# A change to a kernel

A Trainium2 kernel in Tile. Each change is traced through the code before it is run; then its result is given, and at the end why.

## The inputs

From the reference program:

~~~python
kernel_name = 'mk_sandwich_d1_jaxref_r4_19b08c'
~~~

The reference program's inputs, by name, type and shape:

~~~text
L0_attn_x: float32 [1, 2048, 512]
L0_attn_Wq: float32 [512, 512]
L0_attn_Wk: float32 [512, 512]
L0_attn_Wv: float32 [512, 512]
L0_attn_Wo: float32 [512, 512]
L0_attn_Wbeta: float32 [512, 16]
L0_attn_ln_w: float32 [16, 32]
L0_attn_ln_b: float32 [16, 32]
L0_attn_Wg1: float32 [512, 32]
L0_attn_Wg2: float32 [32, 512]
L0_attn_norm_w: float32 [512]
L0_ffn_gate_w: float32 [512, 1536]
L0_ffn_up_w: float32 [512, 1536]
L0_ffn_down_w: float32 [1536, 512]
L0_ffn_gate_scale: float32 [1536]
L0_ffn_up_scale: float32 [1536]
L0_ffn_down_scale: float32 [512]
~~~

## The kernel

This version passes the check below. Parts that the changes do not touch are left out, as marked.

~~~python
from contextlib import ExitStack
import numpy as np
import concourse.bass as bass
import concourse.tile as tile
from concourse import mybir
from concourse._compat import with_exitstack
F32 = mybir.dt.float32
F32R = mybir.dt.float32r
I32 = mybir.dt.int32
AF = mybir.ActivationFunctionType
ALU = mybir.AluOpType
AX = mybir.AxisListType
P = 128
T = 2048
D = 512
NH, DH, CH = 16, 32, 16
NF = 12
NB = T // P
NC = P // CH
NHALF = 4
FB = 512
_CONST = [("ident", 128), ("causal", 128), ("bsel", 16)]
_PARAM = [
    ("lw", 64), ("lb", 64), ("lwt", 4), ("lbt", 4), ("nwt", 4), ("gs", NF), ("us", NF), ("ds", D),
]
SW = 33
def _columns(spec):
    at, out = 0, {}
    for name, n in spec:
        out[name] = (at, at + n)
        at += n
    return out, at
def _constants():
    r = np.arange(P)
    v = {}
    v["ident"] = r[:, None] == r[None, :]
    v["causal"] = r[:, None] <= r[None, :]
    v["bsel"] = r[:, None] == 32 + np.arange(NH)[None, :]
    return np.concatenate([np.asarray(v[n], np.float32).reshape(P, w) for n, w in _CONST], axis=1)
HOP, SIDE_HOP, LOAD = 0.12, 0.5, 3.5
R_W = 1.0
R_PRE, R_SCO, R_POST = 0.0, 0.2, 0.9
class Event:
    def __init__(self):
        self.at = None
    def set(self, at):
        self.at = at
class Slots:
    def __init__(self, n):
        self.free = [0.0] * n
    def put(self, at):
        self.free.append(at)
class Sched:
    SLACK = {"PE": 0.3, "DVE": 0.1, "ACT": 0.1, "POOL": 0.0, "SP": 0.0}
    def __init__(self):
        self.engine = {"PE": 0.0, "DVE": 0.0, "ACT": 0.0, "POOL": 0.0, "SP": 0.0}
        self.tasks = []
        self.table = None
        self.now = 0.0
    def add(self, gen, rank, chain=False):
        task = dict(gen=gen, rank=rank, ready=self.now, last=None, chain=chain, need=None)
        self.tasks.append(task)
        self._advance(task, None)
    def _advance(self, task, value):
        try:
            task["req"] = task["gen"].send(value)
        except StopIteration:
            self.tasks.remove(task)
    def _settle(self):
        again = True
        while again:
            again = False
            for task in sorted(self.tasks, key=lambda t: t["rank"]):
                kind = task["req"][0]
                if kind == "wait" and task["req"][1].at is not None:
                    task["ready"] = max(task["ready"], task["req"][1].at)
                    task["last"] = None
# ... lines 78 to 94 left out
    def _us(self, task):
        us, table = task["req"][2], task["req"][5]
        return us + (1.28 if table not in (None, self.table) else 0.0)
    def _start(self, task):
        eng = task["req"][1]
        hop = 0.0 if task["last"] in (None, eng) else HOP if task["chain"] else SIDE_HOP
        return max(self.engine[eng], task["ready"] + hop)
    def run(self):
        while True:
            self._settle()
            ops = [t for t in self.tasks if t["req"][0] == "op"]
            if not ops:
                assert not self.tasks, [t["gen"].__name__ for t in self.tasks]
                return
            need = {}
            for t in ops:
                if t["chain"]:
                    at = self._start(t)
                    need[t["req"][1]] = at
                    for eng, after in (t["req"][3] or {}).items():
                        need.setdefault(eng, at + after)
            best = None
            for eng in self.engine:
                mine = [(self._start(t), t) for t in ops if t["req"][1] == eng]
                fit = [
                    (s, t) for s, t in mine
                    if t["chain"] or eng not in need or s + self._us(t) <= need[eng] + self.SLACK[eng]
                ]
                if not fit:
                    continue
                first = min(s for s, _ in fit)
                s, t = min(((s, t) for s, t in fit if s <= first + 1e-9), key=lambda x: x[1]["rank"])
                if best is None or s < best[0]:
                    best = (s, t)
            s, t = best
            eng, dur = t["req"][1], self._us(t)
            self.table = t["req"][5] or self.table
            self.engine[eng] = s + dur
            self.now = max(self.now, s)
            t["ready"] = s + dur + t["req"][4]
            t["last"] = eng
            self._advance(t, t["ready"])
def op(eng, us, need=None, late=0.0, table=None):
    return ("op", eng, us, need, late, table)
@with_exitstack
# ... lines 140 to 155 left out
):
    nc = tc.nc
    PSUM = bass.MemoryType.PSUM
    tt, ts, stt = nc.vector.tensor_tensor, nc.vector.tensor_scalar, nc.vector.scalar_tensor_tensor
    gtt, act, dma = nc.gpsimd.tensor_tensor, nc.scalar.activation, nc.sync.dma_start
    const = ctx.enter_context(tc.tile_pool(name="const", bufs=1))
    small = ctx.enter_context(tc.tile_pool(name="small", bufs=4))
    dram = ctx.enter_context(tc.tile_pool(name="dram", bufs=1, space=bass.MemoryType.DRAM))
    def rsqrt(src, shape, scale, eps, pool, tag):
        xs = pool.tile(shape, F32, tag=tag + "x", name=tag + "x")
        ts(xs, src, scale, eps, ALU.mult, ALU.add)
        yi = pool.tile(shape, I32, tag=tag + "i", name=tag + "i")
        ts(yi, xs.bitcast(I32), 1, None, ALU.logical_shift_right)
        ts(yi, yi, -1.0, 1597463007.0, ALU.mult, ALU.add)
        y = yi.bitcast(F32)
        for n in range(3):
            t = pool.tile(shape, F32, tag=tag + "t", name=tag + "t")
            tt(t, xs, y, ALU.mult)
            stt(t, t, -0.5, y, ALU.mult, ALU.mult)
            z = pool.tile(shape, F32, tag=tag + f"y{n % 2}", name=tag + f"y{n}")
            stt(z, t, 1.5, y, ALU.add, ALU.mult)
            y = z
        return y
    eps5 = const.tile([P, 1], F32, tag="eps5", name="eps5")
    nc.vector.memset(eps5, 1e-5)
    eps6 = const.tile([P, 1], F32, tag="eps6", name="eps6")
    nc.vector.memset(eps6, 1e-6)
    cap = const.tile([P, 1], F32, tag="cap", name="cap")
    nc.vector.memset(cap, -(2.0**109) * 448.0**2)
    xa = const.tile([P, NB, D], F32, tag="xa", name="xa")
    xr = x.rearrange("o (n p) d -> p (o n) d", p=P)
    outr = out.rearrange("o (n p) d -> p (o n) d", p=P)
# ... lines 188 to 190 left out
    cs = const.tile([P, cn], F32, tag="cs", name="cs")
    nc.scalar.dma_start(cs, cst)
    ps = const.tile([P, pn], F32, tag="ps", name="ps")
    nc.gpsimd.dma_start(ps, prm)
    def C(name):
        return cs[:, ccol[name][0] : ccol[name][1]]
    def V(name):
        return ps[:, pcol[name][0] : pcol[name][1]]
    ident, causal, bsel = C("ident"), C("causal"), C("bsel")
    nwt, gsc, usc, dsc = V("nwt"), V("gs"), V("us"), V("ds")
    w8d = [dram.tile([P, 3, D], F32, tag=f"w8d{f}", name=f"w8d{f}") for f in range(NF)]
    with ExitStack() as st1:
        w1 = st1.enter_context(tc.tile_pool(name="w1", bufs=1))
        b2 = st1.enter_context(tc.tile_pool(name="b2", bufs=2))
        b1 = st1.enter_context(tc.tile_pool(name="b1", bufs=1))
        sc = st1.enter_context(tc.tile_pool(name="sc", bufs=2))
        state = st1.enter_context(tc.tile_pool(name="state", bufs=3))
        p_kh = st1.enter_context(tc.tile_pool(name="p_kh", bufs=1, space=PSUM))
        p_up = st1.enter_context(tc.tile_pool(name="p_up", bufs=1, space=PSUM))
        p_gen = st1.enter_context(tc.tile_pool(name="p_gen", bufs=5, space=PSUM))
        def load_w(src, name):
            t = w1.tile([P, 4, D], F32, tag=name, name=name)
            dma(t, src.rearrange("(k p) n -> p k n", p=P))
            return t
        wk_s = load_w(wk, "wk_s")
        wv_s = load_w(wv, "wv_s")
        wgb_s = w1.tile([P, 4, P], F32, tag="wgb_s", name="wgb_s")
        nc.scalar.dma_start(wgb_s, wgb.rearrange("(k p) n -> p k n", p=P))
        wg2_s = w1.tile([P, D], F32, tag="wg2_s", name="wg2_s")
        nc.scalar.dma_start(wg2_s, wg2)
        wq_s = load_w(wq, "wq_s")
        dma(xa[:, 1:2, :], xr[:, 1:2, :])
        wo_s = load_w(wo, "wo_s")
        for n in range(2, NB, 2):
            dma(xa[:, n : n + 2, :], xr[:, n : n + 2, :])
        lwb = w1.tile([P, D], F32, tag="lwb", name="lwb")
        lbb = w1.tile([P, D], F32, tag="lbb", name="lbb")
# ... lines 228 to 232 left out
        wbb = w1.tile([P, D], F32, tag="wbb", name="wbb")
# ... lines 234 to 238 left out
        for n in range(2):
            t = w1.tile([P, NC, 4, 64], F32, tag=f"kb{n}", name=f"kb{n}")
            nc.gpsimd.memset(t, 0.0)
            kbs.append(t)
            t = w1.tile([P, NHALF, 2, P], F32, tag=f"kr{n}", name=f"kr{n}")
            nc.gpsimd.memset(t, 0.0)
            krs.append(t)
            t = w1.tile([P, NHALF, 2, 3, SW], F32, tag=f"row{n}", name=f"row{n}")
# ... lines 247 to 250 left out
            t = w1.tile([P, NHALF, 6, 2], F32, tag=f"z{n}", name=f"z{n}")
            nc.vector.memset(t, -float(DH))
            zs.append(t)
            t = w1.tile([P, 2, 5, SW], F32, tag=f"e{n}", name=f"e{n}")
# ... lines 255 to 257 left out
        nums = p_kh.tile([P, D], F32, tag="kh", name="kh")
        kh = nums[:, 0 : 2 * DH].rearrange("p (r e) -> p r e", r=2)
        ups = p_up.tile([P, 2, D], F32, tag="up", name="up")
        up = ups[:, :, 0 : 2 * DH]
        sched = Sched()
        gen, tables = Slots(5), Slots(1)
        ready = [Event() for _ in range(NB)]
# ... lines 265 to 270 left out
        done = [Event() for _ in range(NB)]
        made = [Event() for _ in range(NB)]
        front = [Event() for _ in range(NB)]
        kr_in = [Event() for _ in range(2 * NB)]
        data = [{n: Event() for n in ("last_ot", "stored", "scored", "beta", "qt_in")} for _ in range(NB)]
        kc_d = [dram.tile([P, D], F32, tag=f"kc_d{n}", name=f"kc_d{n}") for n in range(2)]
        tg_d = [dram.tile([P, NH, SW], F32, tag=f"tg_d{n}", name=f"tg_d{n}") for n in range(2)]
        vb_d = [dram.tile([P, D], F32, tag=f"vb_d{n}", name=f"vb_d{n}") for n in range(2)]
        heads = [P, NH, DH]
        def by_head(ap):
            return ap.rearrange("p (h e) -> p h e", e=DH)
        def over(ap):
            return ap.unsqueeze(2).to_broadcast(heads)
        def head_rsqrt(src, scale, tag):
            yield op("ACT", 0.65)
            sq = b2.tile([P, D], F32, tag="sq", name="sq")
            act(sq, src, AF.Square)
            yield op("DVE", 0.73)
            ss = small.tile([P, NH], F32, tag=tag + "s", name="ss")
            nc.vector.tensor_reduce(ss, by_head(sq), AX.X, ALU.add)
            yield ("take", tables, 1)
            end = yield op("ACT", 0.3, table="sqrt")
            z = small.tile([P, NH], F32, tag=tag + "z", name="z")
            act(z, ss, AF.Sqrt, bias=eps6, scale=scale)
            tables.put(end)
            yield op("DVE", 0.28)
            r = small.tile([P, NH], F32, tag=tag + "r", name="r")
            nc.vector.reciprocal(r, z)
            return r
        def norm_row(src, tag):
            yield op("DVE", 0.73)
            st = small.tile([P, 6], F32, tag=tag + "st", name="st")
            nc.vector.bn_stats(st, src)
            yield op("DVE", 0.18)
            mv = small.tile([P, 2], F32, tag=tag + "mv", name="mv")
            nc.vector.bn_aggr(mv, st)
            yield ("take", tables, 1)
            end = yield op("ACT", 0.3, table="sqrt")
            z = small.tile([P, 1], F32, tag=tag + "z", name="z")
            act(z, mv[:, 1:2], AF.Sqrt, bias=eps5)
            tables.put(end)
            yield op("DVE", 0.4)
            r = small.tile([P, 1], F32, tag=tag + "r", name="r")
            nc.vector.reciprocal(r, z)
            nb = small.tile([P, 1], F32, tag=tag + "nb", name="nb")
            stt(nb, mv[:, 0:1], -1.0, r, ALU.mult, ALU.mult)
            return r, nb
        def turned(src, dst):
            yield ("take", gen, 1)
            yield op("PE", 0.6)
            pt = p_gen.tile([P, 4, P], F32, tag="gen", name="pt")
            for k in range(4):
                nc.tensor.transpose(pt[:, k, :], src[:, k * P : (k + 1) * P], ident)
            if dst is not None:
                end = yield op("ACT", 0.65)
                nc.scalar.copy(dst, pt)
                gen.put(end)
            return pt
        def product(lhs, rhs, name):
            yield ("take", gen, 1)
            pp = None
            for k in range(4):
                yield op("PE", 1.0)
                if pp is None:
                    pp = p_gen.tile([P, D], F32, tag="gen", name=name)
                nc.tensor.matmul(pp, lhsT=lhs[:, k, :], rhs=rhs[:, k, :], start=(k == 0), stop=(k == 3))
            return pp
        def pre(b):
            d = data[b]
            if b >= 1:
                yield ("wait", front[b - 1])
            if b >= 2:
                yield ("wait", made[b - 2])
            r, nb = yield from norm_row(xa[:, b, :], "x")
            yield op("ACT", 0.65)
            xn = b1.tile([P, D], F32, tag="xn", name="xn")
            act(xn, xa[:, b, :], AF.Identity, bias=nb, scale=r)
            xt = b2.tile([P, 4, P], F32, tag="xt", name="xt")
# ... lines 349 to 355 left out
            kn = b2.tile([P, D], F32, tag="kn", name="kn")
# ... lines 357 to 369 left out
            if b >= 2:
                yield ("wait", begun[b - 1])
                yield ("wait", at_in[b - 2])
            pt = yield from turned(kn, None)
            yield op("ACT", 0.65)
            kt = b2.tile([P, 4, P], F32, tag="kt", name="kt")
# ... lines 376 to 385 left out
            ready[b].set(end)
            yield ("wait", d["stored"])
            yield ("wait", d["scored"])
            made[b].set(end)
        def load_kr(b, half, stored):
            yield ("wait", stored)
            n = 2 * b + half
            if n >= 2:
                yield ("wait", half_out[n - 2])
            src = kc_d[b % 2].rearrange("(c n i) (r q e) -> q n c (i r) e", c=CH, n=2, r=2, q=8)
            dst = krs[n % 2].rearrange("p i r k -> p (i r) k")
            for q in range(8):
                t = yield op("SP", 0.6)
                sl, at = slice(CH * q, CH * q + CH), 32 * (q % 4)
                dma(dst[sl, :, at : at + DH], src[q, half])
            kr_in[n].set(t + LOAD)
        def pre_v(b, xt, got_k):
            d = data[b]
            pv = yield from product(xt, wv_s, "pv")
            if b:
                yield ("wait", data[b - 1]["stored"])
            end = yield op("ACT", 0.65)
            u = b1.tile([P, D], F32, tag="u", name="u")
            nc.scalar.copy(u, pv)
            gen.put(end)
            yield ("wait", got_k)
            yield op("POOL", 1.35)
            gtt(u, u, d["kn"], ALU.subtract)
# ... lines 414 to 418 left out
            m = small.tile([P, NH], F32, tag="tm", name="tm")
# ... lines 420 to 423 left out
            tg = b1.tile([P, NH, SW], F32, tag="tg", name="tg")
            gtt(tg[:, :, 0:DH], by_head(u), over(m), ALU.subtract)
            yield ("wait", d["beta"])
            yield op("ACT", 0.3)
            act(tg[:, :, DH], d["sb"], AF.Copy, scale=-2.0)
# ... lines 429 to 433 left out
            for half in range(2):
                sched.add(load_rows(b, half), rank=b + R_PRE - 1)
        def load_rows(b, half):
            n = 2 * b + half
            if n >= 2:
                yield ("wait", half_out[n - 2])
            row = rows[n % 2]
            t = yield op("SP", 0.6)
            src = tg_d[b % 2].rearrange("(n c i) (r q) e -> n q (c i r) e", c=CH, n=2, r=2)
            dma(row.rearrange("p i r s e -> p (i r) s e")[:, :, 2, :], src[half])
            yield ("at", t + LOAD)
            t = yield op("POOL", 0.2)
            nc.gpsimd.tensor_copy(zs[n % 2][:, :, 4, :], row[:, :, :, 2, DH])
            half_in[n].set(t)
        def pre_sig(b, xt):
# ... lines 449 to 451 left out
            for k in range(4):
                yield op("PE", 0.28)
                if pg is None:
                    pg = p_gen.tile([P, P], F32, tag="gen", name="pg")
                nc.tensor.matmul(pg, lhsT=wgb_s[:, k, :], rhs=xt[:, k, :], start=(k == 0), stop=(k == 3))
            end = yield op("ACT", 0.3)
            gb = b1.tile([P, P], F32, tag="gb", name="gb")
            nc.scalar.copy(gb, pg)
            gen.put(end)
            if b >= 1:
                yield ("wait", data[b - 1]["scored"])
            if b >= 3:
                yield ("wait", done[b - 3])
            yield ("take", gen, 3)
            yield op("PE", 0.28)
            pb = p_gen.tile([P, NH], F32, tag="gen", name="pb")
            nc.tensor.matmul(pb, lhsT=gb, rhs=bsel, start=True, stop=True)
            yield op("PE", 1.0)
            pgt = p_gen.tile([P, D], F32, tag="gen", name="pgt")
            nc.tensor.matmul(pgt, lhsT=gb, rhs=wg2_s, start=True, stop=True)
            pq = None
            for k in range(4):
                yield op("PE", 1.0)
                if pq is None:
                    pq = p_gen.tile([P, D], F32, tag="gen", name="pq")
                nc.tensor.matmul(pq, lhsT=xt[:, k, :], rhs=wq_s[:, k, :], start=(k == 0), stop=(k == 3))
            front[b].set(sched.now)
            sb = b2.tile([P, NH], F32, tag="sb", name="sb")
            sg = b2.tile([P, D], F32, tag="sg", name="sg", bufs=3)
            sq = b1.tile([P, D], F32, tag="sgq", name="sgq")
# ... lines 482 to 492 left out
            act(small.tile([P, 1], F32, tag="back", name="back"), eps6, AF.Sqrt)
# ... lines 494 to 499 left out
            q = b2.tile([P, D], F32, tag="q", name="q", bufs=3)
            tt(q, pq, sq, ALU.mult)
            gen.put(end)
            qt = b2.tile([P, 4, P], F32, tag="qt", name="qt", bufs=3)
# ... lines 504 to 510 left out
        def scores(b):
            d = data[b]
            yield ("wait", ready[b])
            yield ("wait", d["qt_in"])
            if b:
                yield ("wait", at_out[b - 1])
            at = b1.tile([P, NH, P], F32, tag="at", name="at")
            yield ("take", gen, 4)
            pa = []
            for g in range(4):
                yield op("PE", 0.5)
                for h in range(4):
                    sl = slice(32 * h, 32 * h + 32)
                    if g == 0:
                        pa.append(p_gen.tile([P, 4, P], F32, tag="gen", name="pa"))
                    nc.tensor.matmul(
                        pa[h][:, g, :], lhsT=d["kt"][sl, g, :], rhs=d["qt"][sl, g, :], start=True, stop=True,
                    )
            for h in range(4):
                end = yield op("ACT", 0.65)
                view = at[:, h : NH : 4, :]
                nc.scalar.copy(view, pa[h])
                gen.put(end)
                sched.add(mask(b, view, h), rank=b + R_SCO)
            d["at"] = at
        def mask(b, view, h):
            t = yield op("POOL", 1.35)
            gtt(view, view, causal.unsqueeze(1).to_broadcast([P, 4, P]), ALU.mult)
            if h == 3:
                at_in[b].set(t)
        def post(b):
            d = data[b]
            if b:
                yield ("wait", at_out[b - 1])
            if b > 1:
                yield ("wait", done[b - 2])
            yield ("wait", vb_out[b])
            yield ("wait", at_in[b])
            yield op("SP", 0.5, late=LOAD)
            vbt = b1.tile([P, D], F32, tag="vbt", name="vbt")
# ... lines 551 to 553 left out
            for g in range(4):
                yield op("PE", 0.4)
                if qh is None:
                    qh = p_gen.tile([P, 4, P], F32, tag="gen", name="qh")
# ... lines 558 to 572 left out
            oh = b2.tile([P, 4, P], F32, tag="oh", name="oh", bufs=1)
# ... lines 574 to 577 left out
            r = yield from head_rsqrt(pt, 1.0 / DH, "q")
            end = yield op("DVE", 0.75)
            o = b2.tile([P, D], F32, tag="o", name="o")
# ... lines 581 to 588 left out
            r = yield from head_rsqrt(o, 1.0 / DH, "o")
            yield op("POOL", 1.35)
            gtt(by_head(o), by_head(o), over(r), ALU.mult)
            if b:
                yield ("wait", d["last_ot"])
            ot = b1.tile([P, 4, P], F32, tag="ot", name="ot")
            yield from turned(o, ot)
# ... lines 596 to 598 left out
            r, nb = yield from norm_row(po, "y")
            if b:
                yield ("wait", done[b - 1])
            end = yield op("ACT", 0.65)
            y = b1.tile([P, D], F32, tag="y", name="y")
# ... lines 604 to 629 left out
        def chain():
            ops = chain_ops()
            S = state.tile([P, 4, DH], F32, tag="S0", name="S0")
            nc.vector.memset(S, 0.0)
            full = [P, 2, DH]
            for b in range(NB):
                yield ("wait", ready[b])
                if b >= 2:
                    yield ("wait", at_out[b - 2])
                for i in range(NC):
                    n, ii = 2 * b + i // NHALF, i % NHALF
# ... lines 641 to 649 left out
                    if ii == 0:
                        yield ("wait", half_in[n])
                    e = es[i % 2]
                    yield next(step)
# ... lines 654 to 659 left out
                    sd = small.tile([P, 2], F32, tag="sd", name="sd")
# ... lines 661 to 668 left out
                    k1 = small.tile([P, 2, 2], F32, tag="k1", name="k1")
# ... lines 670 to 676 left out
                    k2 = small.tile([P, 2, 2], F32, tag="k2", name="k2")
                    tt(k2, y[:, 0:4:3, :], sd.unsqueeze(1).to_broadcast([P, 2, 2]), ALU.mult)
                    yield next(step)
                    k3 = small.tile([P, 2], F32, tag="k3", name="k3")
                    stt(k3, y[:, 2, :], -1.0, k2[:, 0, :], ALU.mult, ALU.subtract)
                    t4 = yield next(step)
                    k4 = small.tile([P, 2], F32, tag="k4", name="k4")
# ... lines 684 to 689 left out
                    vb = sc.tile([P, 2, DH], F32, tag="vb", name="vb", bufs=3)
# ... lines 691 to 693 left out
                    if ii == 0:
                        yield ("wait", kr_in[n])
                    t = yield next(step)
                    for r in range(2):
# ... lines 698 to 706 left out
                    S2 = state.tile([P, 4, DH], F32, tag="S0" if i == NC - 1 else "S", name="S")
# ... lines 708 to 711 left out
                    S = S2
        def give(b, i, vb):
            yield op("SP", 0.6, late=2.5)
            dst = vb_d[b % 2].rearrange("(n c) (r q e) -> n q c r e", c=CH, r=2, q=8)
            dma(dst[i], vb)
            if i == NC - 1:
                vb_out[b].set(sched.engine["SP"] + LOAD - 1.0)
        rawp = st1.enter_context(tc.tile_pool(name="raw", bufs=2))
        rnd = st1.enter_context(tc.tile_pool(name="rnd", bufs=2))
        def weights():
            yield ("wait", begun[0])
            for f in range(NF):
                cols = slice(f * P, (f + 1) * P)
                yield ("rank", 1.3 * f + R_W)
                for part in range(3):
                    yield op("SP", 0.5, late=LOAD + 1.0)
                    raw = rawp.tile([P, D], F32, tag="raw", name=f"raw{f}_{part}")
                    if part < 2:
                        src = (gate_w, up_w)[part][:, cols].rearrange("(k p) n -> p k n", p=P)
                        dma(raw.rearrange("p (k n) -> p k n", k=4), src)
                    else:
                        dma(raw, down_w[cols, :])
                    yield op("DVE", 0.6)
                    m = rnd.tile([P, D], F32, tag="m", name="m")
                    ts(m.bitcast(I32), raw.bitcast(I32), 0x7F800000, None, ALU.bitwise_and)
                    yield op("DVE", 0.6)
                    ts(m, m, 2.0**-6, 1.5 * 2.0**20, ALU.max, ALU.mult)
                    yield op("POOL", 1.35)
                    v = raw
                    gtt(v, raw, m, ALU.add)
                    yield op("POOL", 1.35)
                    gtt(v, v, m, ALU.subtract)
                    yield op("ACT", 0.65)
                    act(m, v, AF.Square)
                    yield op("ACT", 0.65)
                    act(m, m, AF.Relu, bias=cap, scale=2.0**109)
                    yield op("ACT", 0.65)
                    act(m, m, AF.Copy, scale=2.0**100)
                    yield op("DVE", 0.73)
                    w = rnd.tile([P, D], F32R, tag="w", name="w", bufs=1)
                    stt(w, m, 0.0, v, ALU.mult, ALU.add)
                    yield op("SP", 0.5, late=2.5)
                    dma(w8d[f][:, part, :], w.bitcast(F32))
        with tc.manual_schedule():
# ... lines 756 to 761 left out
            sched.run()
    small2 = ctx.enter_context(tc.tile_pool(name="small2", bufs=4))
    w8p = ctx.enter_context(tc.tile_pool(name="w8", bufs=1))
    fb = ctx.enter_context(tc.tile_pool(name="fb", bufs=2))
    ft = ctx.enter_context(tc.tile_pool(name="ft", bufs=2))
    p_gu = ctx.enter_context(tc.tile_pool(name="p_gu", bufs=4, space=PSUM))
    p_acc = ctx.enter_context(tc.tile_pool(name="p_acc", bufs=4, space=PSUM))
    w8 = []
    for tb in range(T // FB):
        nt = FB // P
        xh = fb.tile([P, 4, FB], F32R, tag="xh", name=f"xh_{tb}")
        xl = fb.tile([P, 4, FB], F32R, tag="xl", name=f"xl_{tb}")
        st = small2.tile([P, nt, 6], F32, tag="st2", name="st2")
        mv = small2.tile([P, nt, 2], F32, tag="mv2", name="mv2")
        for s in range(nt):
            nc.vector.bn_stats(st[:, s, :], xa[:, tb * nt + s, :])
            nc.vector.bn_aggr(mv[:, s, :], st[:, s, :])
        rs = rsqrt(mv[:, :, 1], [P, nt], 1.0, 1e-5, small2, "r2")
        for s in range(nt):
            xn = ft.tile([P, D], F32, tag="xn2", name="xn2")
            ts(xn, xa[:, tb * nt + s, :], mv[:, s, 0:1], rs[:, s : s + 1], ALU.subtract, ALU.mult)
            pt = p_gu.tile([P, 4, P], F32, tag="gu", name="pt2")
            for k in range(4):
                nc.tensor.transpose(pt[:, k, :], xn[:, k * P : (k + 1) * P], ident)
            cut = slice(s * P, (s + 1) * P)
            nc.scalar.copy(xh[:, :, cut], pt)
            tt(xl[:, :, cut], pt, xh[:, :, cut].bitcast(F32), ALU.subtract)
        acc = [p_acc.tile([P, D], F32, tag="acc", name=f"acc{tb}_{s}") for s in range(nt)]
        for f in range(NF):
            if tb == 0:
                w8.append(w8p.tile([P, 3, D], F32R, tag=f"w8_{f}", name=f"w8_{f}"))
                dma(w8[f].bitcast(F32), w8d[f])
            w = w8[f]
            both = []
            for half in range(2):
                pp = p_gu.tile([P, FB], F32, tag="gu", name="gu")
                for k in range(4):
                    for i, part in enumerate((xh, xl)):
                        nc.tensor.matmul(
                            pp, lhsT=w[:, half, k * P : (k + 1) * P], rhs=part[:, k, :],
                            start=(k == 0 and i == 0), stop=(k == 3 and i == 1),
                        )
                both.append(pp)
            pg, pu = both
            sg = ft.tile([P, FB], F32, tag="sg2", name="sg2")
            nc.scalar.activation(sg, pg, AF.Sigmoid, scale=gsc[:, f : f + 1])
            stt(sg, pg, gsc[:, f : f + 1], sg, ALU.mult, ALU.mult)
            h = sg
            stt(h, pu, usc[:, f : f + 1], sg, ALU.mult, ALU.mult)
            hh = ft.tile([P, FB], F32R, tag="hh", name="hh")
            nc.scalar.copy(hh, h)
            hl = ft.tile([P, FB], F32R, tag="hl", name="hl")
            tt(hl, h, hh.bitcast(F32), ALU.subtract)
            for s in range(nt):
                for i, part in enumerate((hh, hl)):
                    nc.tensor.matmul(
                        acc[s], lhsT=part[:, s * P : (s + 1) * P], rhs=w[:, 2, :],
                        start=(f == 0 and i == 0), stop=(f == NF - 1 and i == 1),
                    )
        for s in range(nt):
            y = ft.tile([P, D], F32, tag="y", name="y")
            tt(y, acc[s], dsc, ALU.mult)
            st = small2.tile([P, 6], F32, tag="st3", name="st3")
            mv = small2.tile([P, 2], F32, tag="mv3", name="mv3")
            nc.vector.bn_stats(st, y)
            nc.vector.bn_aggr(mv, st)
            rs = rsqrt(mv[:, 1:2], [P, 1], 1.0, 1e-5, small2, "r3")
            ts(y, y, mv[:, 0:1], rs, ALU.subtract, ALU.mult)
            nc.gpsimd.tensor_tensor(y, y, xa[:, tb * nt + s, :], ALU.add)
            nc.sync.dma_start(outr[:, tb * nt + s, :], y)
def kernel(**inputs):
    import concourse.bacc as _bacc
    from concourse.bass_utils import run_bass_kernel_spmd as _run
    a = {k: np.asarray(v) for k, v in inputs.items()}
    def rows_jhc(v):
        v = v.reshape(2, 2, 4, 1, DH).transpose(1, 2, 3, 0, 4)
        return np.broadcast_to(v, (2, 4, CH, 2, DH)).reshape(P, 2 * DH)
    def rows_hd(v):
        return v.reshape(4, P).T
    wgb = np.zeros((D, P), np.float32)
    wgb[:, 0:32] = a["L0_attn_Wg1"]
    wgb[:, 32:48] = a["L0_attn_Wbeta"]
    wg2 = np.zeros((P, D), np.float32)
    wg2[0:32, :] = a["L0_attn_Wg2"]
    prm = np.concatenate(
        [
            rows_jhc(a["L0_attn_ln_w"]),
            rows_jhc(a["L0_attn_ln_b"]),
            rows_hd(a["L0_attn_ln_w"]),
            rows_hd(a["L0_attn_ln_b"]),
            rows_hd(a["L0_attn_norm_w"]),
            a["L0_ffn_gate_scale"].reshape(NF, P).T,
            a["L0_ffn_up_scale"].reshape(NF, P).T,
            np.broadcast_to(a["L0_ffn_down_scale"], (P, D)),
        ],
        axis=1,
    )
    ins = {
        "x": a["L0_attn_x"],
        "wq": a["L0_attn_Wq"],
        "wk": a["L0_attn_Wk"],
        "wv": a["L0_attn_Wv"],
        "wo": a["L0_attn_Wo"],
        "wgb": wgb,
        "wg2": wg2,
        "gate_w": a["L0_ffn_gate_w"],
        "up_w": a["L0_ffn_up_w"],
        "down_w": a["L0_ffn_down_w"],
        "cst": _constants(),
        "prm": prm,
    }
    nc = _bacc.Bacc("TRN2", target_bir_lowering=False, num_devices=1)
    arrays, args = {}, []
    for name, v in ins.items():
        v = np.ascontiguousarray(v)
        arrays[f"in_{name}_dram"] = v
        args.append(
            nc.dram_tensor(f"in_{name}_dram", v.shape, mybir.dt.from_np(v.dtype), kind="ExternalInput").ap()
        )
    args.append(nc.dram_tensor("out_0_dram", (1, T, D), F32, kind="ExternalOutput").ap())
    with tile.TileContext(nc, schedule_with_timeline_sim=True) as tc:
        kernel_body(tc, *args)
    r = _run(nc, [arrays], core_ids=[0])
    return r.results[0]["out_0_dram"]
~~~

## The check

Each version is built for the chip and then run in the instruction-level simulator with its race detector on. The run must end, and the outputs must be finite and agree with the reference within bounds. A version can fail by a data race, a semaphore race, a deadlock, NaN or inf, wrong values, a read of memory that it has not written, or a refusal by the build. The simulator fills memory that was never written with NaN and refuses most reads of bytes that still belong to an earlier tile. Tile gives a tile its slot at its first write; tiles of one tag take their slots in the order in which the code first writes them, while other ready work may be reordered; a deadlock over slots is found when the kernel is built.

## Change 1, to the kernel above

~~~diff
--- before.py
+++ after.py
@@ -38,6 +38,7 @@
     v["bsel"] = r[:, None] == 32 + np.arange(NH)[None, :]
     return np.concatenate([np.asarray(v[n], np.float32).reshape(P, w) for n, w in _CONST], axis=1)
 HOP, SIDE_HOP, LOAD = 0.12, 0.5, 3.5
+HB, TAIL = 5, 4
 R_W = 1.0
 R_PRE, R_SCO, R_POST = 0.0, 0.2, 0.9
 class Event:
@@ -199,17 +200,21 @@
     ident, causal, bsel = C("ident"), C("causal"), C("bsel")
     nwt, gsc, usc, dsc = V("nwt"), V("gs"), V("us"), V("ds")
     w8d = [dram.tile([P, 3, D], F32, tag=f"w8d{f}", name=f"w8d{f}") for f in range(NF)]
+    EARLY = 4
+    keep = ctx.enter_context(tc.tile_pool(name="keep", bufs=1))
+    p_gen = ctx.enter_context(tc.tile_pool(name="p_gen", bufs=5, space=PSUM))
+    w8 = [keep.tile([P, 3, D], F32R, tag=f"w8_{f}", name=f"w8_{f}") if 3 <= f < EARLY else None for f in range(NF)]
     with ExitStack() as st1:
+        st_p = ExitStack()
         w1 = st1.enter_context(tc.tile_pool(name="w1", bufs=1))
         b2 = st1.enter_context(tc.tile_pool(name="b2", bufs=2))
         b1 = st1.enter_context(tc.tile_pool(name="b1", bufs=1))
         sc = st1.enter_context(tc.tile_pool(name="sc", bufs=2))
         state = st1.enter_context(tc.tile_pool(name="state", bufs=3))
-        p_kh = st1.enter_context(tc.tile_pool(name="p_kh", bufs=1, space=PSUM))
-        p_up = st1.enter_context(tc.tile_pool(name="p_up", bufs=1, space=PSUM))
-        p_gen = st1.enter_context(tc.tile_pool(name="p_gen", bufs=5, space=PSUM))
-        def load_w(src, name):
-            t = w1.tile([P, 4, D], F32, tag=name, name=name)
+        p_kh = st_p.enter_context(tc.tile_pool(name="p_kh", bufs=1, space=PSUM))
+        p_up = st_p.enter_context(tc.tile_pool(name="p_up", bufs=1, space=PSUM))
+        def load_w(src, name, pool=keep):
+            t = pool.tile([P, 4, D], F32, tag=name, name=name)
             dma(t, src.rearrange("(k p) n -> p k n", p=P))
             return t
         wk_s = load_w(wk, "wk_s")
@@ -220,7 +225,7 @@
         nc.scalar.dma_start(wg2_s, wg2)
         wq_s = load_w(wq, "wq_s")
         dma(xa[:, 1:2, :], xr[:, 1:2, :])
-        wo_s = load_w(wo, "wo_s")
+        wo_s = load_w(wo, "wo_s", w1)
         for n in range(2, NB, 2):
             dma(xa[:, n : n + 2, :], xr[:, n : n + 2, :])
         lwb = w1.tile([P, D], F32, tag="lwb", name="lwb")
@@ -237,10 +242,10 @@
         kbs, krs, rows, zs, es = [], [], [], [], []
         lw3 = V("lw").rearrange("p (r e) -> p r e", r=2)
         for n in range(2):
-            t = w1.tile([P, NC, 4, 64], F32, tag=f"kb{n}", name=f"kb{n}")
+            t = keep.tile([P, NC, 4, 64], F32, tag=f"kb{n}", name=f"kb{n}")
             nc.gpsimd.memset(t, 0.0)
             kbs.append(t)
-            t = w1.tile([P, NHALF, 2, P], F32, tag=f"kr{n}", name=f"kr{n}")
+            t = keep.tile([P, NHALF, 2, P], F32, tag=f"kr{n}", name=f"kr{n}")
             nc.gpsimd.memset(t, 0.0)
             krs.append(t)
             t = w1.tile([P, NHALF, 2, 3, SW], F32, tag=f"row{n}", name=f"row{n}")
@@ -269,6 +274,8 @@
         at_in = [Event() for _ in range(NB)]
         at_out = [Event() for _ in range(NB)]
         done = [Event() for _ in range(NB)]
+        chain_end = Event()
+        rounded = [Event() for _ in range(NF)]
         made = [Event() for _ in range(NB)]
         front = [Event() for _ in range(NB)]
         kr_in = [Event() for _ in range(2 * NB)]
@@ -281,13 +288,16 @@
             return ap.rearrange("p (h e) -> p h e", e=DH)
         def over(ap):
             return ap.unsqueeze(2).to_broadcast(heads)
-        def head_rsqrt(src, scale, tag):
+        def head_rsqrt(src, scale, tag, newton=False):
             yield op("ACT", 0.65)
             sq = b2.tile([P, D], F32, tag="sq", name="sq")
             act(sq, src, AF.Square)
             yield op("DVE", 0.73)
             ss = small.tile([P, NH], F32, tag=tag + "s", name="ss")
             nc.vector.tensor_reduce(ss, by_head(sq), AX.X, ALU.add)
+            if newton:
+                yield op("DVE", 2.4)
+                return rsqrt(ss, [P, NH], scale, 1e-6, small, tag + "n")
             yield ("take", tables, 1)
             end = yield op("ACT", 0.3, table="sqrt")
             z = small.tile([P, NH], F32, tag=tag + "z", name="z")
@@ -297,21 +307,25 @@
             r = small.tile([P, NH], F32, tag=tag + "r", name="r")
             nc.vector.reciprocal(r, z)
             return r
-        def norm_row(src, tag):
+        def norm_row(src, tag, newton=False):
             yield op("DVE", 0.73)
             st = small.tile([P, 6], F32, tag=tag + "st", name="st")
             nc.vector.bn_stats(st, src)
             yield op("DVE", 0.18)
             mv = small.tile([P, 2], F32, tag=tag + "mv", name="mv")
             nc.vector.bn_aggr(mv, st)
-            yield ("take", tables, 1)
-            end = yield op("ACT", 0.3, table="sqrt")
-            z = small.tile([P, 1], F32, tag=tag + "z", name="z")
-            act(z, mv[:, 1:2], AF.Sqrt, bias=eps5)
-            tables.put(end)
-            yield op("DVE", 0.4)
-            r = small.tile([P, 1], F32, tag=tag + "r", name="r")
-            nc.vector.reciprocal(r, z)
+            if newton:
+                yield op("DVE", 2.4)
+                r = rsqrt(mv[:, 1:2], [P, 1], 1.0, 1e-5, small, tag + "n")
+            else:
+                yield ("take", tables, 1)
+                end = yield op("ACT", 0.3, table="sqrt")
+                z = small.tile([P, 1], F32, tag=tag + "z", name="z")
+                act(z, mv[:, 1:2], AF.Sqrt, bias=eps5)
+                tables.put(end)
+                yield op("DVE", 0.4)
+                r = small.tile([P, 1], F32, tag=tag + "r", name="r")
+                nc.vector.reciprocal(r, z)
             nb = small.tile([P, 1], F32, tag=tag + "nb", name="nb")
             stt(nb, mv[:, 0:1], -1.0, r, ALU.mult, ALU.mult)
             return r, nb
@@ -575,7 +589,7 @@
             gen.put(end)
             pt = yield from turned(oh.rearrange("p g t -> p (g t)"), None)
             pt = pt.rearrange("p g e -> p (g e)")
-            r = yield from head_rsqrt(pt, 1.0 / DH, "q")
+            r = yield from head_rsqrt(pt, 1.0 / DH, "q", b == NB - 1)
             end = yield op("DVE", 0.75)
             o = b2.tile([P, D], F32, tag="o", name="o")
             tt(by_head(o), by_head(pt), over(r), ALU.mult)
@@ -586,7 +600,7 @@
             gtt(o, o, d["q"], ALU.add)
             yield op("POOL", 1.35)
             gtt(o, o, d["sg"], ALU.mult)
-            r = yield from head_rsqrt(o, 1.0 / DH, "o")
+            r = yield from head_rsqrt(o, 1.0 / DH, "o", b == NB - 1)
             yield op("POOL", 1.35)
             gtt(by_head(o), by_head(o), over(r), ALU.mult)
             if b:
@@ -596,7 +610,7 @@
             po = yield from product(ot, wo_s, "po")
             if b + 1 < NB:
                 data[b + 1]["last_ot"].set(0.0)
-            r, nb = yield from norm_row(po, "y")
+            r, nb = yield from norm_row(po, "y", b == NB - 1)
             if b:
                 yield ("wait", done[b - 1])
             end = yield op("ACT", 0.65)
@@ -710,6 +724,9 @@
                         up.rearrange("p j (r e) -> p r j e", r=2), ALU.add,
                     )
                     S = S2
+            st_p.close()
+            more["p_gu"] = ctx.enter_context(tc.tile_pool(name="p_gu", bufs=3, space=PSUM))
+            chain_end.set(sched.engine["DVE"])
         def give(b, i, vb):
             yield op("SP", 0.6, late=2.5)
             dst = vb_d[b % 2].rearrange("(n c) (r q e) -> n q c r e", c=CH, r=2, q=8)
@@ -750,8 +767,176 @@
                     yield op("DVE", 0.73)
                     w = rnd.tile([P, D], F32R, tag="w", name="w", bufs=1)
                     stt(w, m, 0.0, v, ALU.mult, ALU.add)
-                    yield op("SP", 0.5, late=2.5)
+                    end = yield op("SP", 0.5, late=2.5)
                     dma(w8d[f][:, part, :], w.bitcast(F32))
+                rounded[f].set(end)
+        NT, NX = FB // P, T // FB
+        more = {}
+        gus, sgs, hs = Slots(3), Slots(1), Slots(2)
+        w_in = [Event() for _ in range(NF)]
+        x_in = [Event() for _ in range(NX)]
+        x_out = [Event() for _ in range(NX)]
+        x_next = [Event() for _ in range(NX)]
+        xs, accs, h_in = {}, {}, {}
+        def ffn_load(f):
+            yield ("wait", rounded[f])
+            if f < 3:
+                for ev in (ready[NB - 1], front[NB - 1], data[NB - 1]["stored"]):
+                    yield ("wait", ev)
+                t = keep.tile([P, 4, D], F32R, tag=("wk_s", "wv_s", "wq_s")[f], name=f"w8_{f}")
+                w8[f] = t[:, 0:3, :]
+            elif f >= EARLY:
+                w8[f] = more["w8p"].tile([P, 3, D], F32R, tag=f"w8_{f}", name=f"w8_{f}")
+            end = yield op("SP", 0.6, late=LOAD + 1.0)
+            dma(w8[f].bitcast(F32), w8d[f])
+            w_in[f].set(end)
+        def ffn_pre(tb):
+            yield ("wait", done[NT * tb + NT - 1])
+            yield ("wait", chain_end)
+            if tb:
+                yield ("wait", x_next[tb - 1])
+            if tb > 1:
+                yield ("wait", x_out[tb - 2])
+            st = small.tile([P, NT, 6], F32, tag="st2", name="st2", bufs=2)
+            mv = small.tile([P, NT, 2], F32, tag="mv2", name="mv2", bufs=2)
+            for s in range(NT):
+                yield op("DVE", 0.93)
+                nc.vector.bn_stats(st[:, s, :], xa[:, tb * NT + s, :])
+                nc.vector.bn_aggr(mv[:, s, :], st[:, s, :])
+            yield op("DVE", 2.5)
+            rs = rsqrt(mv[:, :, 1], [P, NT], 1.0, 1e-5, small, "r2")
+            if tb % 2 == 0:
+                xh = keep.tile([P, 4, FB], F32R, tag="kb0", name=f"xh_{tb}")
+                xl = keep.tile([P, 4, FB], F32R, tag="kb1", name=f"xl_{tb}")
+            else:
+                xh = more["fb"].tile([P, 4, FB], F32R, tag="xh", name=f"xh_{tb}")
+                xl = more["fb"].tile([P, 4, FB], F32R, tag="xl", name=f"xl_{tb}")
+            xs[tb] = (xh, xl)
+            for s in range(NT):
+                yield op("DVE", 0.57)
+                xn = more["tmp"].tile([P, D], F32, tag="xn", name="xn2")
+                ts(xn, xa[:, tb * NT + s, :], mv[:, s, 0:1], rs[:, s : s + 1], ALU.subtract, ALU.mult)
+                yield ("take", gen, 1)
+                yield op("PE", 0.6)
+                pt = p_gen.tile([P, 4, P], F32, tag="gen", name="pt2")
+                for k in range(4):
+                    nc.tensor.transpose(pt[:, k, :], xn[:, k * P : (k + 1) * P], ident)
+                cut = slice(s * P, (s + 1) * P)
+                yield op("ACT", 0.62)
+                nc.scalar.copy(xh[:, :, cut], pt)
+                end = yield op("DVE", 0.73)
+                tt(xl[:, :, cut], pt, xh[:, :, cut].bitcast(F32), ALU.subtract)
+                gen.put(end)
+            x_in[tb].set(end)
+        def ffn(tb, lo, hi):
+            yield ("wait", x_in[tb])
+            xh, xl = xs[tb]
+            for f in range(lo, hi):
+                yield ("wait", w_in[f])
+                w, both = w8[f], []
+                for half in range(2):
+                    yield ("take", gus, 1)
+                    pp = None
+                    for k in range(4):
+                        end = yield op("PE", 0.46)
+                        if pp is None:
+                            pp = more["p_gu"].tile([P, FB], F32, tag="gu", name="gu")
+                        for i, part in enumerate((xh, xl)):
+                            nc.tensor.matmul(
+                                pp, lhsT=w[:, half, k * P : (k + 1) * P], rhs=part[:, k, :],
+                                start=(k == 0 and i == 0), stop=(k == 3 and i == 1),
+                            )
+                    both.append(pp)
+                h_in[tb, f] = [None, Event()]
+                sched.add(ffn_h(tb, f, *both), rank=90)
+                if f == NF - 1:
+                    x_out[tb].set(end)
+                if f == 5:
+                    x_next[tb].set(end)
+                if f > lo and not (tb == NX - 1 and f > NF - TAIL):
+                    yield from ffn_down(tb, [f - 1])
+            if hi < NF:
+                yield from ffn_down(tb, [hi - 1])
+            else:
+                yield from ffn_down(tb, list(range(NF - (TAIL if tb == NX - 1 else 1), NF)))
+        def ffn_down(tb, slices):
+            if slices[0] == 0:
+                yield ("take", gen, NT)
+                accs[tb] = [p_gen.tile([P, D], F32, tag="gen", name=f"acc{tb}_{s}") for s in range(NT)]
+            for s in range(NT):
+                for f in slices:
+                    yield ("wait", h_in[tb, f][1])
+                    end = yield op("PE", 0.46)
+                    h = h_in[tb, f][0]
+                    for i in range(2):
+                        nc.tensor.matmul(
+                            accs[tb][s], lhsT=h[:, i, s * P : (s + 1) * P], rhs=w8[f][:, 2, :],
+                            start=(f == 0 and i == 0), stop=(f == NF - 1 and i == 1),
+                        )
+                    if s == NT - 1:
+                        hs.put(end)
+                if slices[-1] == NF - 1:
+                    sched.add(ffn_out(tb, s), rank=95)
+        def ffn_h(tb, f, pg, pu):
+            yield ("take", sgs, 1)
+            yield ("take", tables, 1)
+            end = yield op("ACT", 0.72, table="sig")
+            sg = more["tmp"].tile([P, FB], F32, tag=more["sg"][f % len(more["sg"])], name="sg")
+            act(sg, pg, AF.Sigmoid, scale=gsc[:, f : f + 1])
+            tables.put(end)
+            end = yield op("DVE", 0.78)
+            stt(sg, pg, gsc[:, f : f + 1], sg, ALU.mult, ALU.mult)
+            gus.put(end)
+            end = yield op("DVE", 0.78)
+            stt(sg, pu, usc[:, f : f + 1], sg, ALU.mult, ALU.mult)
+            gus.put(end)
+            yield ("take", hs, 1)
+            yield op("ACT", 0.65)
+            pool, tags = more["h"]
+            h = pool.tile([P, 2, FB], F32R, tag=tags[f % len(tags)], name="h")
+            nc.scalar.copy(h[:, 0, :], sg)
+            end = yield op("DVE", 0.73)
+            tt(h[:, 1, :], sg, h[:, 0, :].bitcast(F32), ALU.subtract)
+            sgs.put(end)
+            h_in[tb, f][0] = h
+            h_in[tb, f][1].set(end)
+        def ffn_out(tb, s):
+            b, last = tb * NT + s, tb == NX - 1
+            end = yield op("DVE", 0.75)
+            y = more["ft"].tile([P, D], F32, tag="y", name="y")
+            tt(y, accs[tb][s], dsc, ALU.mult)
+            gen.put(end)
+            yield op("DVE", 0.93)
+            st = more["small"].tile([P, 6], F32, tag="st3", name="st3")
+            mv = more["small"].tile([P, 2], F32, tag="mv3", name="mv3")
+            nc.vector.bn_stats(st, y)
+            nc.vector.bn_aggr(mv, st)
+            if last:
+                yield ("take", tables, 1)
+                end = yield op("ACT", 0.3, table="sqrt")
+                z = more["small"].tile([P, 1], F32, tag="z3", name="z3")
+                act(z, mv[:, 1:2], AF.Sqrt, bias=eps5)
+                tables.put(end)
+                yield op("DVE", 0.4)
+                r = more["small"].tile([P, 1], F32, tag="r3", name="r3")
+                nc.vector.reciprocal(r, z)
+            else:
+                yield op("DVE", 2.7)
+                r = rsqrt(mv[:, 1:2], [P, 1], 1.0, 1e-5, more["small"], "n3")
+            nb = more["small"].tile([P, 1], F32, tag="nb3", name="nb3")
+            stt(nb, mv[:, 0:1], -1.0, r, ALU.mult, ALU.mult)
+            yield op("ACT", 0.8)
+            act(y, y, AF.Identity, bias=nb, scale=r)
+            if last and s == NT - 1:
+                yield op("DVE", 0.73)
+                tt(y, y, xa[:, b, :], ALU.add)
+            else:
+                yield op("POOL", 1.35)
+                gtt(y, y, xa[:, b, :], ALU.add)
+            yield op("SP", 0.6)
+            dma(outr[:, b, :], y)
+        more.update(tmp=b1, sg=("u", "tg"), h=(keep, ("kr0", "kr1")))
+        sgs.put(0.0)
         with tc.manual_schedule():
             sched.add(chain(), rank=-10, chain=True)
             for b in range(NB):
@@ -759,76 +944,26 @@
                 sched.add(scores(b), rank=b + R_SCO)
                 sched.add(post(b), rank=b + R_POST)
             sched.add(weights(), rank=100)
+            for f in range(EARLY):
+                sched.add(ffn_load(f), rank=110)
+            sched.add(ffn_pre(0), rank=110)
+            sched.add(ffn(0, 0, EARLY), rank=120)
             sched.run()
-    small2 = ctx.enter_context(tc.tile_pool(name="small2", bufs=4))
-    w8p = ctx.enter_context(tc.tile_pool(name="w8", bufs=1))
-    fb = ctx.enter_context(tc.tile_pool(name="fb", bufs=2))
-    ft = ctx.enter_context(tc.tile_pool(name="ft", bufs=2))
-    p_gu = ctx.enter_context(tc.tile_pool(name="p_gu", bufs=4, space=PSUM))
-    p_acc = ctx.enter_context(tc.tile_pool(name="p_acc", bufs=4, space=PSUM))
-    w8 = []
-    for tb in range(T // FB):
-        nt = FB // P
-        xh = fb.tile([P, 4, FB], F32R, tag="xh", name=f"xh_{tb}")
-        xl = fb.tile([P, 4, FB], F32R, tag="xl", name=f"xl_{tb}")
-        st = small2.tile([P, nt, 6], F32, tag="st2", name="st2")
-        mv = small2.tile([P, nt, 2], F32, tag="mv2", name="mv2")
-        for s in range(nt):
-            nc.vector.bn_stats(st[:, s, :], xa[:, tb * nt + s, :])
-            nc.vector.bn_aggr(mv[:, s, :], st[:, s, :])
-        rs = rsqrt(mv[:, :, 1], [P, nt], 1.0, 1e-5, small2, "r2")
-        for s in range(nt):
-            xn = ft.tile([P, D], F32, tag="xn2", name="xn2")
-            ts(xn, xa[:, tb * nt + s, :], mv[:, s, 0:1], rs[:, s : s + 1], ALU.subtract, ALU.mult)
-            pt = p_gu.tile([P, 4, P], F32, tag="gu", name="pt2")
-            for k in range(4):
-                nc.tensor.transpose(pt[:, k, :], xn[:, k * P : (k + 1) * P], ident)
-            cut = slice(s * P, (s + 1) * P)
-            nc.scalar.copy(xh[:, :, cut], pt)
-            tt(xl[:, :, cut], pt, xh[:, :, cut].bitcast(F32), ALU.subtract)
-        acc = [p_acc.tile([P, D], F32, tag="acc", name=f"acc{tb}_{s}") for s in range(nt)]
-        for f in range(NF):
-            if tb == 0:
-                w8.append(w8p.tile([P, 3, D], F32R, tag=f"w8_{f}", name=f"w8_{f}"))
-                dma(w8[f].bitcast(F32), w8d[f])
-            w = w8[f]
-            both = []
-            for half in range(2):
-                pp = p_gu.tile([P, FB], F32, tag="gu", name="gu")
-                for k in range(4):
-                    for i, part in enumerate((xh, xl)):
-                        nc.tensor.matmul(
-                            pp, lhsT=w[:, half, k * P : (k + 1) * P], rhs=part[:, k, :],
-                            start=(k == 0 and i == 0), stop=(k == 3 and i == 1),
-                        )
-                both.append(pp)
-            pg, pu = both
-            sg = ft.tile([P, FB], F32, tag="sg2", name="sg2")
-            nc.scalar.activation(sg, pg, AF.Sigmoid, scale=gsc[:, f : f + 1])
-            stt(sg, pg, gsc[:, f : f + 1], sg, ALU.mult, ALU.mult)
-            h = sg
-            stt(h, pu, usc[:, f : f + 1], sg, ALU.mult, ALU.mult)
-            hh = ft.tile([P, FB], F32R, tag="hh", name="hh")
-            nc.scalar.copy(hh, h)
-            hl = ft.tile([P, FB], F32R, tag="hl", name="hl")
-            tt(hl, h, hh.bitcast(F32), ALU.subtract)
-            for s in range(nt):
-                for i, part in enumerate((hh, hl)):
-                    nc.tensor.matmul(
-                        acc[s], lhsT=part[:, s * P : (s + 1) * P], rhs=w[:, 2, :],
-                        start=(f == 0 and i == 0), stop=(f == NF - 1 and i == 1),
-                    )
-        for s in range(nt):
-            y = ft.tile([P, D], F32, tag="y", name="y")
-            tt(y, acc[s], dsc, ALU.mult)
-            st = small2.tile([P, 6], F32, tag="st3", name="st3")
-            mv = small2.tile([P, 2], F32, tag="mv3", name="mv3")
-            nc.vector.bn_stats(st, y)
-            nc.vector.bn_aggr(mv, st)
-            rs = rsqrt(mv[:, 1:2], [P, 1], 1.0, 1e-5, small2, "r3")
-            ts(y, y, mv[:, 0:1], rs, ALU.subtract, ALU.mult)
-            nc.gpsimd.tensor_tensor(y, y, xa[:, tb * nt + s, :], ALU.add)
-            nc.sync.dma_start(outr[:, tb * nt + s, :], y)
+    more["w8p"] = ctx.enter_context(tc.tile_pool(name="w8", bufs=1))
+    more["fb"] = ctx.enter_context(tc.tile_pool(name="fb", bufs=1))
+    more["ft"] = more["tmp"] = ctx.enter_context(tc.tile_pool(name="ft", bufs=2))
+    more["small"] = ctx.enter_context(tc.tile_pool(name="small2", bufs=4))
+    hp = ctx.enter_context(tc.tile_pool(name="hp", bufs=HB))
+    more.update(sg=("sg",), h=(hp, ("h",)))
+    hs.free = [0.0] * HB
+    with tc.manual_schedule():
+        for f in range(EARLY, NF):
+            sched.add(ffn_load(f), rank=110)
+        for tb in range(NX):
+            if tb:
+                sched.add(ffn_pre(tb), rank=110)
+            sched.add(ffn(tb, 0 if tb else EARLY, NF), rank=120 + tb)
+        sched.run()
 def kernel(**inputs):
     import concourse.bacc as _bacc
     from concourse.bass_utils import run_bass_kernel_spmd as _run
~~~

### Trace

1. Inventory, in diff order.
 - Constants: `HB, TAIL = 5, 4`.
 - Pools: new `keep` (SBUF, bufs=1). `p_gen` (5 banks) moves to `ctx`. `p_kh` and `p_up` move to `st_p`. `w8[3]` sits in `keep`.
 - `load_w` puts wk, wv and wq in `keep`, and wo in `w1`. `kb{n}` and `kr{n}` move to `keep`.
 - Events: `chain_end`, `rounded`.
 - `head_rsqrt` and `norm_row` gain a Newton path, used by post(15).
 - The end of `chain` closes `st_p`, opens `p_gu` (bufs=3) and sets `chain_end`.
 - `weights` sets `rounded[f]`.
 - New generators: `ffn_load`, `ffn_pre`, `ffn`, `ffn_down`, `ffn_h`, `ffn_out`, with slots gus 3, sgs 1+1, hs 2 then 5.
 - The first schedule adds f=0..3 of block 0. The second opens `w8p`, `fb`, `ft` (bufs=2), `small2` (4) and `hp` (5) and runs the rest. The old straight-line FFN is removed.

2. PSUM space. Before: `p_gen` 5 banks + `kh` 1 + `up` [P,2,512] F32 = 2 banks, 8 in all. After `st_p.close()`: 5 + 3 = 8. `p_gu` is first used in `ffn`, behind `x_in`, behind `yield ("wait", chain_end)`. Closed by that wait. Whether an omitted line outside `chain` touches `nums` cannot be seen.

3. SBUF in the second schedule. `xa` is 32 KiB; `keep` is 24 + 16 + 8 + 6 = 54; `w8p` 8 × 6 = 48; `fb` 16; `ft` three 2 KiB tags × 2 = 12; `hp` 5 × 4 = 20; `cs` and `ps` about 4. That is about 186 KiB plus the small pools, against roughly 208 usable on the Trainium skill's SBUF page. The first schedule's total cannot be formed, but its growth is mainly one 6 KiB tile.

4. Reuse of wk_s, wv_s, wq_s. `ffn_load(f<3)` waits for `ready[15]`, `front[15]` and `data[15]["stored"]`. `front` is set after the pq matmuls are emitted, which covers wq. The sites where wk is read and `stored` is set are left out; the names fit. Tile shapes are both [P,4,D]; only 0:3 is written and only 0:3 is read.

5. Reuse of kb, kr, u, tg, xn. xh is 4·512 = 2048 words and kb is 8·4·64 = 2048. h is 1024 words and kr is 4·2·128 = 1024. sg's 512 fit `u` (512) and `tg` (528). All first new writes sit behind `chain_end`. For f=0..3: f=2 is added only after `ffn_down(tb, [0])`, which waits for h(0); so `u` and `kr0` are free in code order. f=3 follows down(1) in the same way. Closed by the `f > lo` branch.

6. Token counts. Each f takes two gus; `ffn_h` returns one after the last read of pg and one after the last read of pu. For hs in the last block, f=9, 10 and 11 skip their downs, so 8, 9, 10 and 11 stay live, four of HB=5. `hs.free = [0.0] * HB` comes when all four takes of the first run have been put back. gen: the accumulators hold 4 of 5 and `ffn_pre` needs one. If ffn(1) starts early it stops at its down(0), holding two h buffers, and ffn(0) keeps three. That closes for the second run. In the first run post(15) must live on one gen token; its take is left out, so nothing is claimed.

7. Accumulation. Each `acc` is its own bank, `start` at f=0, i=0 and `stop` at f=11, i=1; in the tail f runs 8..11 inside s. The Trainium skill's PSUM page makes the first matmul of a group clear the written bits of its own bank; no two groups share one. Values agree.

8. `ffn_out` slots. `y = more["ft"].tile([P, D], F32, tag="y", name="y")` draws from `tc.tile_pool(name="ft", bufs=2)`. Four `ffn_out` tasks exist per block, and no `Slots` counts y; `gen.put(end)` returns only the PSUM bank. Can y(2) be first written, in emitted order, before y(0)'s remaining DVE work? y(0) is released only after `dma(outr[:, b, :], y)`.

9. Blocks 0..2. The outs are added 0.46 apart. At equal start and rank, the earlier task in the list wins. Out(0) keeps DVE for 0.75 + 0.93 + 2.7 = 4.38, since its next op is ready exactly when DVE frees; then out(1) to 8.76. Out(0) then goes ACT 4.88 to 5.68, POOL 6.18 to 7.53, SP at 8.03. Out(2) writes y at about 8.76 or later, when out(0) has nothing left on DVE. These blocks appear safe, though narrowly: the Newton path keeps the DVE part in one run.

10. Block 3, `last` true. Down runs s outer over f=8..11, so each s costs 4 × 0.46 = 1.84 on PE. Put the start of s=0's final matmul at 0. The outs are added at 0, 1.84, 3.68, 5.52.
 - out(0): DVE multiply 0 to 0.75, statistics to 1.68. Then `act(z, ..., AF.Sqrt)` on ACT: 1.68 + SIDE_HOP 0.5 = 2.18, lasting 0.3 + 1.28 because the table is "sig"; end 3.76. Its reciprocal and `nb` on DVE start at 3.76 + 0.5 = 4.26.
 - out(1): DVE 1.84 to 3.52.
 - out(2): ready 3.68, DVE free at 3.52, so `tt(y, accs[tb][s], dsc, ALU.mult)` starts at 3.68, ahead of 4.26.
 DVE emission is thus tt(0), bn(0), tt(1), bn(1), tt(2), then reciprocal(0) and nb(0).

11. Does something else reorder these? On DVE, only h(11)'s final subtract could interfere, and s=0's down waits for it, so it precedes time 0. ACT has no sigmoid left. The chain is finished, so `need` is empty and every op is eligible.

12. Consequence. tt(2) needs a third y slot; both are held by y(0) and y(1). y(0)'s release needs its store, which needs the POOL add, then `act(y, y, AF.Identity, bias=nb, scale=r)`, then r and nb from DVE, emitted after tt(2). y(1) is in the same position: its reciprocal comes still later. The Trainium skill states VectorE's queue is strict FIFO, so under the emitted order tt(2) blocks the instructions that would free it. The cycle is over slots.

13. What could save it: if the builder moved reciprocal(0) ahead of tt(2) as ready work, the cycle would vanish. The code runs inside `tc.manual_schedule()` and guards other reused tags with events or `Slots` (gus, sgs, hs, `done[b-1]` for the earlier y). That points to the emitted order being kept.

14. Remaining places. POOL ops in `ffn_out` use SBUF only. y is finite and written before every read. `st3`, `mv3`, `z3`, `r3` and `nb3` have 4 buffers for 4 outs, enough. w8d loads follow the `rounded` stores.

15. Weighing. The y tag in the last block, two slots for four interleaved outs, is the one open place and follows from the printed scheduling numbers. Reordering inside the builder, or an unseen line, leaves some room. The forecast is a deadlock over the slots of `y`, expected when the kernel is built.

Verdict before the run: it deadlocks (chance of passing: 22 in 100).

### Result

The version deadlocked.

~~~text
DeadlockException: Deadlock detected!
Tile y_11030 (needed by I-11031, InstTensorTensor from kernel.py::907) is waiting for a slot of tag 'y' (without tag= or offset=, a tile's tag is its name) of pool 'ft' (bufs=2); all of that tag's slots are held by y_11000, y_11014.
If the tiles on a line above must be live at the same time, raise bufs= for their tag or give some of them another tag.
  line 1017, in kernel: with tile.TileContext(nc, schedule_with_timeline_sim=True) as tc:
~~~

## Trying a fix

Step 12 found it: y_11030, needed by I-11031, is the third y, and y_11000 and y_11014 fill bufs=2 of 'ft' while their releases stand behind it on VectorE. The four outs of the last block interleave, so y needs NT slots, as st3, mv3, z3, r3 and nb3 already have.

~~~diff
--- before.py
+++ after.py
@@ -904,5 +904,5 @@
             b, last = tb * NT + s, tb == NX - 1
             end = yield op("DVE", 0.75)
-            y = more["ft"].tile([P, D], F32, tag="y", name="y")
+            y = more["ft"].tile([P, D], F32, tag="y", name="y", bufs=NT)
             tt(y, accs[tb][s], dsc, ALU.mult)
             gen.put(end)
~~~

With four y slots, no out of the last block waits for a sibling's store, and the outs of block 2 are emitted well before. The two extra slots add 4 KiB to about 186 KiB plus the small pools, under the roughly 208 KiB usable. The remaining risk is a race or wrong values that the deadlock hid, since the failed build never reached the simulator; the printed tokens and events give no sign of one. Chance of passing: 86 in 100.

The patched version passed the check.

The run confirms that four slots for `y` remove the deadlock and that the version passes the check, though the patched version was not run on a chip. The patch cures the fault, adds no order, and costs 4 KiB of SBUF.

"so y needs NT slots" is stronger than shown: the message asks for a third slot. No other tag needed mending. "their releases stand behind it on VectorE" is loose: each release follows a store issued on SP, and what stands behind the third write on VectorE is the reciprocals and `nb` that those stores depend on.

## Why change 1 failed

Tiles of one tag that are live together need that many slots, a rule that the message itself states. Under `tc.manual_schedule()` the emitted order was not rearranged here, so a waiting write must not stand ahead, on the same queue, of instructions on which the release of its slot depends.

Before the change two slots were enough: the code wrote each `y` and carried it through its store before it wrote the next.

On a chip. The build stops while the instructions are being ordered, so no program exists and nothing reaches a chip.

The trace in hindsight. Steps 8, 10, 11 and 12 decided it and hold, step 10 above all: 3.68 comes before 4.26. The ids likely point to the last block: gaps of 14 and 16 fit six ids per out plus eight matmuls, the second gap also holding the s=0 `z3` tile and its Sqrt.

Step 10 adds 0.5 after a `take`, whose handling is left out. Without that hop the reciprocal is ready at 3.76, still after 3.68.

The message settles step 13's doubt: the emitted order was not rearranged to escape the cycle. Step 9 leaves out the next block's `ffn_h` work, so its times are a hand estimate; its conclusion is borne out as far as the ids place the stuck tiles in the last block. Step 3's total rises by 4 KiB, to about 190 plus the small pools, and the patched version built. Steps 2, 4 and 6 leave points on unprinted lines.

To carry over. When a straight loop becomes interleaved tasks under a manual schedule, count for each tag the tiles first written before the earliest one's last use is emitted, and compare with `bufs`. A count above `bufs` marks a place to examine: the write only waits, unless the release of its slot depends on an instruction that waits behind that write. Look first at tasks that leave an engine and return to it while holding a tile with no token.
